# A change to a kernel

A Trainium2 kernel in Tile for eight cores. Each change is traced through the code before it is run; then its result is given, and at the end why.

## The inputs

From the reference program:

~~~python
kernel_name = 'mk_seq_preln_d2_jaxref_r4_dcb6ec'
~~~

The reference program's inputs, by name, type and shape, before any split over the cores:

~~~text
L0_attn_x: bfloat16 [16, 512, 256]
L0_attn_Wqkv: bfloat16 [256, 768]
L0_attn_Wout: bfloat16 [256, 256]
L0_ffn_Wr: bfloat16 [8, 256]
L0_ffn_br: bfloat16 [8]
L0_ffn_Wl1: bfloat16 [8, 256, 1024]
L0_ffn_bl1: bfloat16 [8, 1024]
L0_ffn_Wl2: bfloat16 [8, 512, 256]
L0_ffn_bl2: bfloat16 [8, 256]
L0_ffn_biases_N: bfloat16 [8]
L1_attn_Wq: bfloat16 [256, 256]
L1_attn_bq: bfloat16 [256]
L1_attn_Wk: bfloat16 [256, 256]
L1_attn_bk: bfloat16 [256]
L1_attn_Wv: bfloat16 [256, 256]
L1_attn_bv: bfloat16 [256]
L1_attn_Wo: bfloat16 [256, 256]
L1_attn_bo: bfloat16 [256]
L1_ffn_weight: bfloat16 [256, 256]
~~~

## The kernel

This version passes the check below. Parts that the changes do not touch are left out, as marked.

~~~python
import numpy as np
import ml_dtypes
from concourse import mybir
BF = mybir.dt.bfloat16
F32 = mybir.dt.float32
AF = mybir.ActivationFunctionType
ALU = mybir.AluOpType
AX = mybir.AxisListType
T = 512
NT = 4
D = 256
H = 16
E = 8
LIM = 60.0
LAG = 2
def input_shard_spec():
    return {"L0_attn_x": (("core_a", "core_b", "hbm"), None, None)}
def _tables():
    t = np.arange(T, dtype=np.float64)
    half = 8
# ... lines 21 to 32 left out
    ident = np.eye(128)
# ... lines 34 to 38 left out
    dup = np.kron(np.eye(4), np.block([[i16, i16], [i16, i16]]))
# ... lines 40 to 43 left out
def kernel(tc, ins, outs):
# ... lines 45 to 49 left out
    PE, DVE, ACT, POOL, SP = nc.tensor, nc.vector, nc.scalar, nc.gpsimd, nc.sync
    from contextlib import ExitStack
    with ExitStack() as st:
        cp = st.enter_context(tc.sbuf_pool(name="const", bufs=1))
        wk = st.enter_context(tc.sbuf_pool(name="work", bufs=2))
        ps_mm = st.enter_context(tc.psum_pool(name="psmm", bufs=8))
        def mmt(shape, dt=F32):
            return ps_mm.tile(shape, dt, name="mm", tag="mm")
        def rows(name, ap):
            return ap.rearrange("(k p) n -> p k n", p=128)
        xin = [cp.tile([128, NT, D], BF, name=f"xin{s}") for s in range(2)]
# ... lines 61 to 65 left out
        w1 = [cp.tile([128, 2, 1024], BF, name=f"w1_{e}") for e in range(E)]
        w2 = [cp.tile([128, 4, D], BF, name=f"w2_{e}") for e in range(E)]
# ... lines 68 to 72 left out
        bl2 = cp.tile([E, D], BF, name="bl2")
# ... lines 74 to 101 left out
        for e in range(2, E):
            SP.dma_start(out=w1[e][:], in_=ins["L0_ffn_Wl1"][e].rearrange("(k p) n -> p k n", p=128))
            SP.dma_start(out=w2[e][:], in_=ins["L0_ffn_Wl2"][e].rearrange("(k p) n -> p k n", p=128))
        ident, M12, M121, dup, ind = bt[:, 0:128], bt[:, 128:384], bt[:, 128:512], bt[:, 512:640], bt[:, 640:644]
        ind8 = bt[:, 644:652]
        M1, M2121 = bt[:, 128:256], bt[:, 256:512]
        ones16 = cp.tile([H, 1], F32, name="ones16")
        DVE.memset(ones16[:], 1.0)
        ok0 = cp.tile([8, 2], F32, name="ok0")
        ok = cp.tile([H, 2], F32, name="ok")
        flag = cp.tile([1, 1], mybir.dt.int32, name="flag")
        ones_r = cp.tile([1, 128], BF, name="ones_r")
        DVE.memset(ones_r[:], 1.0)
        nhalf = cp.tile([128, NT], F32, name="nhalf")
# ... lines 116 to 138 stand in the diff
                    DVE.bn_stats(st6[:, i], self.xs[:, tp * 2 + i])
                for i in range(2):
                    DVE.bn_aggr(self.mv[:, tp * 2 + i], st6[:, i])
# ... lines 142 to 156 stand in the diff
                tabq = tabk = ft[:, 0]
# ... lines 158 to 188 stand in the diff
                for w, src in ((0, q32), (1, kd)):
                    POOL.tensor_tensor(sq[:, w], src[:, c], src[:, c], ALU.mult)
            def norms(c):
                sq = sqs.pop(c)
                p = mmt([128, 2, 4, NT])
                for w in range(2):
                    for t in range(NT):
                        PE.matmul(p[:, w, :, t], lhsT=sq[:, w, t * 128 : (t + 1) * 128], rhs=ind, start=True, stop=True)
                DVE.tensor_reduce(nmax[:, :, c * 4 : c * 4 + 4], p[:], axis=AX.X, op=ALU.max)
            def verdict():
                p = mmt([H, 2, 128], BF)
                for w in range(2):
                    PE.transpose(p[:, w], nmax[:, w], ident)
                m2 = wk.tile([H, 2], F32, name="m2")
                DVE.tensor_reduce(m2[:], p[:], axis=AX.X, op=ALU.max)
                DVE.tensor_tensor(m2[:, 0:1], m2[:, 0:1], m2[:, 1:2], ALU.mult)
                DVE.tensor_scalar(ok[:, s : s + 1], m2[:, 0:1], (LIM / scale) ** 2, None, ALU.is_le)
            def rowmax():
                rm = wk.tile([128, NT, H], F32, name="rm", bufs=1)
                for h in range(H):
                    b, c = 32 * (h % 4), h // 4
                    for t in range(NT):
                        k0 = max(0, t - 1) * 128 if local else 0
                        n = (t + 1) * 128 - k0
                        p = mmt([128, T])
                        PE.matmul(p[:, 0:n], lhsT=q32[b : b + 32, c, t * 128 : (t + 1) * 128], rhs=kd[b : b + 32, c, k0 : k0 + n], start=True, stop=True, tile_position=(b, 0))
                        sc = wk.tile([128, T], F32, name="sc", tag="xf", bufs=1)
                        DVE.tensor_copy(sc[:, 0:n], p[:, 0:n])
                        POOL.affine_select(out=sc[:, n - 128 : n], in_=sc[:, n - 128 : n], pattern=[[-1, 128]], compare_op=ALU.is_ge, fill=-3.0e38, base=0, channel_multiplier=1)
                        if local and n > 128:
                            POOL.affine_select(out=sc[:, 0:128], in_=sc[:, 0:128], pattern=[[1, 128]], compare_op=ALU.is_ge, fill=-3.0e38, base=-1, channel_multiplier=-1)
                        DVE.tensor_reduce(rm[:, t, h : h + 1], sc[:, 0:n], axis=AX.X, op=ALU.max)
                DVE.tensor_scalar_mul(rm[:], rm[:], -1.0)
                hi = wk.tile([128, NT, 4, 32], BF, name="rmh", tag="sq", bufs=2)
                mT = wk.tile([128, 2, T], BF, name="rmT", bufs=1)
                DVE.memset(hi[:], 0.0)
                rm4 = rm[:][:, :, None, :].to_broadcast([128, NT, 4, H])
                for w in range(2):
                    DVE.tensor_copy(hi[:, :, :, 0:H], rm4)
                    p = mmt([128, T], BF)
                    for t in range(NT):
                        PE.transpose(p[:, t * 128 : (t + 1) * 128], hi[:, t].rearrange("p g h -> p (g h)"), ident)
# ... lines 231 to 265 stand in the diff
            def keep_causal(v, n):
                POOL.affine_select(out=v, in_=v, pattern=[[0, 2], [0, n], [1, 128]] if n > 1 else [[0, 2], [1, 128]], compare_op=ALU.is_ge, fill=0.0, base=0, channel_multiplier=-1)
# ... lines 268 to 276 stand in the diff
                        PE.matmul(o, lhsT=kd[b : b + 32, c, kb * 128 : (kb + 1) * 128], rhs=q32[b : b + 32, c, q0:q1], start=True, stop=not exact, tile_position=(b, 0))
                        if exact:
                            h = c * 4 + hp * 2 + r
                            sel = ident[b : b + 32, b + h : b + h + 1].to_broadcast([32, 128])
                            for w in range(2):
# ... lines 282 to 289 stand in the diff
                for r in range(2):
                    ACT.activation(pt[:, r, 0:ncol], scs[r][:, 0:ncol], AF.Exp, scale=scale)
# ... lines 292 to 302 stand in the diff
                    keep_window(v[:, :, 0:3:2], 2)
                    keep_causal(v[:, :, 1:4:2], 2)
                elif ncol == 384 and eng is DVE:
                    for r in range(2):
                        w = v[:, r, 0:3:2]
                        DVE.tensor_tensor(w, w, M1[:, None, :].to_broadcast([128, 2, 128]), ALU.mult)
                elif ncol == 384:
                    keep_causal(v[:, :, 0:3:2], 2)
# ... lines 311 to 340 stand in the diff
                    t = tp * 2 + i
# ... lines 342 to 489 stand in the diff
            ACT.activation(wqk0[:, k, :, :, 0:16], src, AF.Copy)
            ACT.activation(wqk0[:, k, :, :, 16:24], src[:, :, :, 8:16], AF.Copy, scale=-1.0)
            ACT.activation(wqk0[:, k, :, :, 24:32], src[:, :, :, 0:8], AF.Copy)
        wqk0f = wqk0[:].rearrange("p k w h j -> p k w (h j)")
        xa = [cp.tile([128, NT, D], F32, name=f"xa{s}") for s in range(2)]
        wrT = cp.tile([128, 2, E], BF, name="wrT")
        brb = cp.tile([128, 16], F32, name="brb")
        bl1T = cp.tile([128, E, 8], F32, name="bl1T")
        def prep_moe():
            p = mmt([128, 2, E], BF)
            for k in range(2):
                PE.transpose(p[:, k], wr_n[:, k * 128 : (k + 1) * 128], ident[0:E, 0:E])
            DVE.tensor_copy(wrT[:], p[:])
# ... lines 503 to 530 left out
        boe = cp.tile([128, D], F32, name="boe")
        scf = cp.tile([128, 3], F32, name="scf")
        wfT = cp.tile([128, 2, D], BF, name="wfT")
        def prep_l1():
            for i in range(4):
                for k in range(2):
# ... lines 537 to 539 left out
                    if i < 2:
                        ACT.activation(wqk1[:, k, i, :, 0:16], p[:].rearrange("p (h j) -> p h j", j=16), AF.Copy)
                        src = p[:].rearrange("p (h j two) -> p h j two", h=H, two=2)
                        dst = wqk1[:, k, i, :, 16:32].rearrange("p h (j two) -> p h j two", two=2)
# ... lines 544 to 552 left out
            yield
            p = mmt([128, 8], BF)
            PE.transpose(p[:], bqk_r[:].rearrange("p h j -> p (h j)"), ident[0:8, 0:8])
            DVE.tensor_copy(bqkT[:], p[:])
            p = mmt([128, 2], BF)
            PE.transpose(p[:], bk_n[:], ident[0:2, 0:2])
            DVE.tensor_copy(bkT[:], p[:])
            yield
            p = mmt([128, D])
            for k in range(2):
                PE.matmul(p[:], lhsT=bkT[:, k : k + 1].to_broadcast([128, 128]), rhs=wvo1[:, 1, k], start=(k == 0), stop=False)
# ... lines 564 to 569 stand in the diff
            POOL.memset(onesf[:], 1.0)
            yield
            p = mmt([128, 1])
            PE.matmul(p[:], lhsT=onesf[:], rhs=wab[:], start=True, stop=True)
            DVE.tensor_scalar(scf[:, 0:1], p[:], 1.0 / 65536.0, 1e-5, ALU.mult, ALU.max)
            DVE.tensor_scalar_mul(scf[:, 1:2], scf[:, 0:1], 0.5)
            DVE.tensor_scalar_mul(scf[:, 2:3], scf[:, 0:1], -0.5)
            yield
            t1 = cp.tile([128, 2, D], BF, name="t1")
            t2 = cp.tile([128, 2, D], BF, name="t2")
            DVE.tensor_scalar(t1[:], wf_n[:], scf[:, 1:2], None, ALU.is_gt)
            DVE.tensor_scalar(t2[:], wf_n[:], scf[:, 2:3], None, ALU.is_lt)
            DVE.tensor_tensor(t1[:], t1[:], t2[:], ALU.subtract)
            yield
            for k in range(2):
                p = mmt([128, D], BF)
                for o in range(2):
                    PE.transpose(p[:, o * 128 : (o + 1) * 128], t1[:, o, k * 128 : (k + 1) * 128], ident)
                ACT.activation(wfT[:, k], p[:], AF.Copy)
            yield
        mine = [cp.tile([128, NT * D], BF, name="mine0")] + [cp.tile([128, 2 * D + 16 * h], BF, name=f"mine1{h}") for h in range(2)]
        POOL.memset(mine[2][:, 2 * D :], 0.0)
# ... lines 592 to 603 stand in the diff
                    for k in range(2):
                        PE.matmul(p[:, i], lhsT=xT[:, k, t * 128 : (t + 1) * 128], rhs=wfT[:, k], start=(k == 0), stop=(k == 1))
                dst = mine[0][:, tp * 512 : tp * 512 + 512] if s == 0 else mine[1 + tp][:, 0:512]
                DVE.scalar_tensor_tensor(dst.rearrange("p (t d) -> p t d", d=D), p[:], scf[:, 0:1], xs[:, tp * 2 : tp * 2 + 2], ALU.mult, ALU.add)
                yield "ffn"
        GROUP = [list(range(8))]
        every = [nc.dram_tensor("every0", [8, 128, NT * D], BF, kind="Internal").ap()]
        every += [cp.tile([128, 8, 2 * D + 16 * h], BF, name=f"every1{h}")[:] for h in range(2)]
        ov = outs[0].rearrange("(r s) (t p) d -> s p r t d", s=2, p=128)
        def flags():
            p = mmt([1, 1])
# ... lines 615 to 618 left out
        def send(cc, j):
            cc.remote_dma_broadcast_einops(every[j], mine[j][:], remote_sem=cc.sems[j], repeat="R p f -> S R p f" if j == 0 else "R p f -> S p R f")
# ... lines 621 to 626 left out
        def collect(cc, j):
            cc.wait_inc(cc.sems[j], 16, acquire=[every[j]])
            store(j)
        def drain(gen, n=None):
            k = 0
            for _ in gen:
                k += 1
                if n is not None and k >= n:
                    return
        def until(gen, what, cnt=1):
            for y in gen:
                if y == what:
                    cnt -= 1
                    if cnt == 0:
                        return
        def w1s(m, n=8):
            for _ in range(n):
                next(m)
        def mix(m, a, first=True):
            if first:
                w1s(m)
            done = False
            k = 0
            while not done or k < 4:
                if not done:
                    done = next(a) == "norm"
                if k < 4:
                    next(m)
# ... lines 655 to 725 stand in the diff
                collect(cc, 2)
# ... lines 727 to 735 stand in the diff
                    send(cc, j)
                for j in range(3):
                    collect(cc, j)
~~~

## The check

Each version is built for the chip and then run in the instruction-level simulator with its race detector on. The run must end, and the outputs must be finite and agree with the reference within bounds. A version can fail by a data race, a semaphore race, a deadlock, NaN or inf, wrong values, a read of memory that it has not written, or a refusal by the build. The simulator fills memory that was never written with NaN and refuses most reads of bytes that still belong to an earlier tile. Tile gives a tile its slot at its first write; tiles of one tag take their slots in the order in which the code first writes them, while other ready work may be reordered; a deadlock over slots is found when the kernel is built. The race detector takes semaphore waits and drains, with what follows from them, as order. Queue order serves between TensorE's matmuls and transposes, except in the row-tile case below; on another engine it does not order a compute instruction's write after an earlier compute instruction's read, whatever the distance. It also counts as data races, when nothing orders them, two engines on one PSUM bank and 32-partition quadrant, reads included; two matmuls from different row tiles of one tiling mode into one bank and quadrant; and two Pool instructions in which different Q7 cores both read or both write the same 16 partitions, the cores being counted from each operand's start partition. A wait on an engine's compute instruction covers its earlier compute instructions. Most reads of SBUF or PSUM bytes last written under another tensor's name are refused, padding included.

## Change 1, to the kernel above

~~~diff
--- before.py
+++ after.py
@@ -116,23 +116,28 @@
         DVE.memset(nhalf[:], -0.5)
         etile = cp.tile([128, NT], F32, name="etile")
         DVE.memset(etile[:], float(np.exp(1.0)))
+        filler = cp.tile([128, T], BF, name="filler")
+        DVE.memset(filler[:], 0.0)
+        keep_warm = [True]
+        def warm(out):
+            if keep_warm[0]:
+                PE.matmul(out, lhsT=filler[:, 0:128], rhs=filler[:, 0 : out.shape[1]], start=True, stop=True)
+        p = mmt([128, T])
+        for _ in range(10):
+            warm(p[:])
         def transp_half(src, xT, tp):
             pt = mmt([128, 2, 256], BF)
             for i in range(2):
                 for k in range(2):
-                    PE.transpose(pt[:, k, i * 128 : (i + 1) * 128], src[:, tp * 2 + i, k * 128 : (k + 1) * 128], ident)
+                    PE.transpose(pt[:, k, i * 128 : (i + 1) * 128], src[:, i, k * 128 : (k + 1) * 128], ident)
             DVE.tensor_copy(xT[:, :, tp * 256 : (tp + 1) * 256], pt[:])
-        def transp(src, name):
-            xT = wk.tile([128, 2, T], BF, name=name, bufs=1)
-            for tp in range(2):
-                transp_half(src, xT, tp)
-            return xT
         class Norm:
             def __init__(self, xs):
                 self.xs = xs
-                self.mv = wk.tile([128, NT, 2], F32, name="mv", bufs=3)
-                self.rstd = wk.tile([128, NT], F32, name="rstd", bufs=3)
-                self.xn = wk.tile([128, NT, D], BF, name="xn")
+                self.mv = wk.tile([128, NT, 2], F32, name="mv", bufs=5)
+                self.rstd = wk.tile([128, NT], F32, name="rstd", bufs=5)
+                self.xT = wk.tile([128, 2, T], BF, name="xT", bufs=3)
+                self.xn = {}
             def moments(self, tp):
                 st6 = wk.tile([128, 2, 6], F32, name="st6", bufs=4)
                 for i in range(2):
@@ -142,15 +147,20 @@
                 r = self.rstd[:, tp * 2 : tp * 2 + 2]
                 DVE.tensor_scalar_add(r, self.mv[:, tp * 2 : tp * 2 + 2, 1], 1e-5)
                 POOL.tensor_tensor(r, r, nhalf[:, 0:2], ALU.pow)
-            def scale(self, tp, o=None):
-                o = self.xn if o is None else o
-                for t in (tp * 2, tp * 2 + 1):
-                    DVE.tensor_scalar(o[:, t], self.xs[:, t], self.mv[:, t, 0:1], self.rstd[:, t : t + 1], ALU.subtract, ALU.mult)
+            def scale(self, tp):
+                self.xn[tp] = o = wk.tile([128, 2, D], BF, name="xn", bufs=5)
+                for i in range(2):
+                    t = tp * 2 + i
+                    DVE.tensor_scalar(o[:, i], self.xs[:, t], self.mv[:, t, 0:1], self.rstd[:, t : t + 1], ALU.subtract, ALU.mult)
             def transposed(self, tp):
-                if tp == 0:
-                    self.xT = wk.tile([128, 2, T], BF, name="xT", bufs=3)
-                transp_half(self.xn, self.xT, tp)
-                return self.xT
+                transp_half(self.xn[tp], self.xT, tp)
+            def steps(self, tp):
+                self.moments(tp)
+                yield "mom"
+                self.scale(tp)
+                yield "ln"
+                self.transposed(tp)
+                yield "xT"
         def attn(s, layer, xs, xo, mask_eng, exact=False):
             if layer == 0:
                 wqk, wv, wo, bias, scale, local = wqk0f, wqkv[:, :, 512:768], wout, None, 0.25, True
@@ -158,31 +168,39 @@
             else:
                 wqk, wv, wo, bias, scale, local = wqk1f, wvo1[:, 0], wvo1[:, 1], bqkT, 1.0 / 16.0, False
                 tabq, tabk = ft[:, 1], ft[:, 2]
-            ln = Norm(xs)
-            va = wk.tile([128, NT, H, 17], BF, name="va")
-            for tp in range(2):
-                ln.moments(tp)
-                yield "mom"
-                ln.scale(tp)
-                if bias is not None:
-                    for t in (tp * 2, tp * 2 + 1):
-                        POOL.tensor_tensor(xs[:, t], xs[:, t], boe[:], ALU.add)
+            ln = va = q32 = kt = kd = on = nmax = oT = mT = None
+            guard = layer == 1 and not exact
+            def pre(tp):
+                nonlocal ln, va, q32, kt, kd, on, nmax, oT
                 if tp == 0:
+                    ln = Norm(xs)
+                yield from ln.steps(tp)
+                if tp == 0:
+                    va = wk.tile([128, NT, H, 17], BF, name="va")
+                    q32 = wk.tile([128, 4, T], BF, name="q32")
+                    kt = wk.tile([128, 4, T], BF, name="kt", bufs=1)
+                    kd = wk.tile([128, 4, T], BF, name="kd")
+                    on = wk.tile([128, NT, D], BF, name="on")
+                    oT = wk.tile([128, 2, T], BF, name="oT")
+                    if guard:
+                        nmax = wk.tile([128, 2, H], BF, name="nmax")
                     POOL.memset(va[:, :, :, 16:17], 1.0)
-                yield "ln"
-                xT = ln.transposed(tp)
-                p = mmt([128, 2, D])
-                for i in range(2):
-                    t = tp * 2 + i
-                    for k in range(2):
-                        PE.matmul(p[:, i], lhsT=xT[:, k, t * 128 : (t + 1) * 128], rhs=wv[:, k], start=(k == 0), stop=(k == 1))
-                ACT.activation(va[:, tp * 2 : tp * 2 + 2, :, 0:16], p[:].rearrange("p i (h j) -> p i h j", j=16), AF.Copy)
-                yield "xT"
-            q32 = wk.tile([128, 4, T], BF, name="q32")
-            kt = wk.tile([128, 4, T], BF, name="kt", bufs=1)
-            kd = wk.tile([128, 4, T], BF, name="kd")
-            on = wk.tile([128, NT, D], BF, name="on")
-            nmax = wk.tile([128, 2, H], BF, name="nmax")
+                proj(0, tp)
+                yield "p0"
+                dupk(0, tp)
+                yield "d0"
+                vproj(tp)
+                yield "v"
+                proj(1, tp)
+                yield "p1"
+                dupk(1, tp)
+                if exact:
+                    for c in (2, 3):
+                        proj(c, tp)
+                        dupk(c, tp)
+                yield "d1"
+            def half(tp):
+                return slice(tp * 256, tp * 256 + 256)
             sqs = {}
             def squares(c):
                 sqs[c] = sq = wk.tile([128, 2, T], BF, name="sq", tag="sq", bufs=2)
@@ -231,35 +249,31 @@
                     DVE.tensor_copy(mT[:, w], p[:])
                     DVE.tensor_tensor(rm[:], rm[:], hi[:, :, 0, 0:H], ALU.subtract)
                 return mT
-            def proj(c, which=(0, 1)):
-                for dst, tab, w in [((kt, tabk, 1), (q32, tabq, 0))[i] for i in which]:
-                    p = mmt([128, T])
+            def proj(c, tp):
+                for dst, tab, w in ((kt, tabk, 1), (q32, tabq, 0)):
+                    p = mmt([128, 256])
                     for k in range(2):
-                        PE.matmul(p[:], lhsT=wqk[:, k, w, c * 128 : (c + 1) * 128], rhs=xT[:, k], start=(k == 0), stop=(k == 1))
+                        PE.matmul(p[:], lhsT=wqk[:, k, w, c * 128 : (c + 1) * 128], rhs=ln.xT[:, k, half(tp)], start=(k == 0), stop=(k == 1))
                     if bias is None:
-                        DVE.tensor_tensor(dst[:, c], p[:], tab, ALU.mult)
+                        DVE.tensor_tensor(dst[:, c, half(tp)], p[:], tab[:, half(tp)], ALU.mult)
                     else:
-                        DVE.scalar_tensor_tensor(dst[:, c], p[:], bias[:, w * 4 + c : w * 4 + c + 1], tab, ALU.add, ALU.mult)
-            def dupk(c):
-                p = mmt([128, T])
-                PE.matmul(p[:], lhsT=dup, rhs=kt[:, c], start=True, stop=True)
-                ACT.activation(kd[:, c], p[:], AF.Copy)
-            proj(0)
-            dupk(0)
-            yield "pre"
-            guard = layer == 1 and not exact
-            if guard:
-                squares(0)
-            if exact:
-                for c in range(1, 4):
-                    proj(c)
-                    dupk(c)
-                mT = rowmax()
+                        DVE.scalar_tensor_tensor(dst[:, c, half(tp)], p[:], bias[:, w * 4 + c : w * 4 + c + 1], tab[:, half(tp)], ALU.add, ALU.mult)
+            def dupk(c, tp):
+                p = mmt([128, 256])
+                PE.matmul(p[:], lhsT=dup, rhs=kt[:, c, half(tp)], start=True, stop=True)
+                ACT.activation(kd[:, c, half(tp)], p[:], AF.Copy)
+            def vproj(tp):
+                p = mmt([128, 2, D])
+                for i in range(2):
+                    t = tp * 2 + i
+                    for k in range(2):
+                        PE.matmul(p[:, i], lhsT=ln.xT[:, k, t * 128 : (t + 1) * 128], rhs=wv[:, k], start=(k == 0), stop=(k == 1))
+                ACT.activation(va[:, tp * 2 : tp * 2 + 2, :, 0:16], p[:].rearrange("p i (h j) -> p i h j", j=16), AF.Copy)
             if local:
                 groups = [[[(0, 0, 256, 0), (1, 128, 256, 256)]], [[(1, 256, 384, 0), (2, 256, 512, 128), (3, 384, 512, 384)]]]
             else:
                 groups = [[[(0, 0, 256, 0), (1, 128, 256, 256)]], [[(0, 256, 512, 0), (1, 256, 512, 256)], [(2, 256, 512, 0), (3, 384, 512, 256)]]]
-            steps = [(half, c, hp, gi) for half in range(2) for c in range(4) for hp in range(2) for gi in range(len(groups[half]))]
+            steps = [(hf, c, hp, gi) for hf in range(2) for c in range(4) for hp in range(2) for gi in range(len(groups[hf]))]
             scq = {}
             ocs = {}
             ptiles = {}
@@ -268,9 +282,9 @@
             def keep_window(v, n):
                 POOL.affine_select(out=v, in_=v, pattern=[[0, 2], [0, n], [-1, 128]] if n > 1 else [[0, 2], [-1, 128]], compare_op=ALU.is_ge, fill=0.0, base=-1, channel_multiplier=1)
             def scores(i):
-                half, c, hp, gi = steps[i]
+                hf, c, hp, gi = steps[i]
                 scs = [mmt([128, T]) for r in range(2)]
-                for kb, q0, q1, col in groups[half][gi]:
+                for kb, q0, q1, col in groups[hf][gi]:
                     for r in range(2):
                         b = 32 * (hp * 2 + r)
                         o = scs[r][:, col : col + q1 - q0]
@@ -282,8 +296,8 @@
                                 PE.matmul(o, lhsT=sel, rhs=mT[b : b + 32, w, q0:q1], start=False, stop=w == 1, tile_position=(b, 0))
                 scq[i] = scs
             def probs(i):
-                half, c, hp, gi = steps[i]
-                g = groups[half][gi]
+                hf, c, hp, gi = steps[i]
+                g = groups[hf][gi]
                 ncol = g[-1][3] + g[-1][2] - g[-1][1]
                 scs = scq.pop(i)
                 pt = wk.tile([128, 2, T], BF, name="pt", tag="pt", bufs=9)
@@ -292,11 +306,11 @@
                 eng = DVE if mask_eng == "dve" or (mask_eng == "both" and hp == 0) or (i >= len(steps) - 2 and not exact) else POOL
                 v = pt[:].rearrange("p r (n m) -> p r n m", m=128)
                 if local and eng is DVE:
-                    m = (M121, M2121)[half]
+                    m = (M121, M2121)[hf]
                     for r in range(2):
                         DVE.tensor_tensor(pt[:, r, 0:256], pt[:, r, 0:256], m[:, 0:256], ALU.mult)
                         DVE.tensor_tensor(pt[:, r, 256:ncol], pt[:, r, 256:ncol], m[:, 0 : ncol - 256], ALU.mult)
-                elif local and half == 0:
+                elif local and hf == 0:
                     keep_causal(v[:, :, 0:3:2], 2)
                     keep_window(v[:, :, 1], 1)
                 elif local:
@@ -311,30 +325,30 @@
                 for r in range(2):
                     for kb, q0, q1, col in g:
                         for qb in range(q0 // 128, q1 // 128):
-                            ptiles[half, c, hp, r, kb, qb] = (pt[:, r], col + qb * 128 - q0)
+                            ptiles[hf, c, hp, r, kb, qb] = (pt[:, r], col + qb * 128 - q0)
             def values(i):
-                half, c, hp, gi = steps[i]
-                if (half, c) not in ocs:
-                    ocs[half, c] = mmt([128, 2, 4, 17])
-                oc = ocs[half, c]
+                hf, c, hp, gi = steps[i]
+                if (hf, c) not in ocs:
+                    ocs[hf, c] = mmt([128, T])
+                warm(ocs[hf, c][:, 136:T])
+                oc = ocs[hf, c][:, 0:136].rearrange("p (q h j) -> p q h j", q=2, h=4)
                 for r in range(2):
                     hl = hp * 2 + r
                     for q in range(2):
-                        qb = half * 2 + q
-                        kbs = [kb for kb in range(NT) if (half, c, hp, r, kb, qb) in ptiles]
+                        qb = hf * 2 + q
+                        kbs = [kb for kb in range(NT) if (hf, c, hp, r, kb, qb) in ptiles]
                         for j, kb in enumerate(kbs):
-                            ptt, col = ptiles[half, c, hp, r, kb, qb]
+                            ptt, col = ptiles[hf, c, hp, r, kb, qb]
                             PE.matmul(oc[:, q, hl], lhsT=ptt[:, col : col + 128], rhs=va[:, kb, c * 4 + hl], start=(j == 0), stop=(j == len(kbs) - 1))
                 if hp == 1:
                     rec = wk.tile([128, 2, 4], F32, name="rec")
                     DVE.reciprocal(rec[:], oc[:, :, :, 16])
                     DVE.tensor_tensor(
-                        on[:, half * 2 : half * 2 + 2, c * 64 : (c + 1) * 64].rearrange("p t (h j) -> p t h j", j=16),
+                        on[:, hf * 2 : hf * 2 + 2, c * 64 : (c + 1) * 64].rearrange("p t (h j) -> p t h j", j=16),
                         oc[:, :, :, 0:16],
                         rec[:][:, :, :, None].to_broadcast([128, 2, 4, 16]),
                         ALU.mult,
                     )
-            oT = wk.tile([128, 2, T], BF, name="oT")
             def output(tp):
                 p = mmt([128, 2, D])
                 for i in range(2):
@@ -342,148 +356,159 @@
                     for k in range(2):
                         PE.matmul(p[:, i], lhsT=oT[:, k, t * 128 : (t + 1) * 128], rhs=wo[:, k], start=(k == 0), stop=(k == 1))
                 DVE.tensor_tensor(xo[:, tp * 2 : tp * 2 + 2], p[:], xs[:, tp * 2 : tp * 2 + 2], ALU.add)
-            scores(0)
-            if not exact:
-                proj(1)
-                dupk(1)
-            yield "sc0"
-            pend = []
-            for i, (half, c, hp, gi) in enumerate(steps):
-                if i + 1 < len(steps):
-                    scores(i + 1)
-                if not exact and i in (0, 1, 2, 3):
-                    proj(2 + i // 2, [i % 2])
-                probs(i)
-                if not exact and i in (2, 4):
-                    dupk(1 + i // 2)
-                if guard and i in (4, 8, 12):
-                    squares(i // 4)
-                if guard and i in (3, 7, 11, 15):
-                    norms(i // 4)
-                if guard and i == 18:
-                    verdict()
-                while pend and pend[0] + LAG <= i:
+            def main():
+                nonlocal mT
+                if exact:
+                    mT = rowmax()
+                scores(0)
+                yield "sc0"
+                pend = []
+                for i, (hf, c, hp, gi) in enumerate(steps):
+                    if i + 1 < len(steps):
+                        scores(i + 1)
+                    if not exact and i in (0, 2, 8, 10):
+                        proj(2 + i % 8 // 2, i // 8)
+                    probs(i)
+                    if not exact and i in (1, 3, 9, 11):
+                        dupk(2 + i % 8 // 2, i // 8)
+                    if bias is not None and i in (1, 2, 9, 10):
+                        t = (i - 1) % 8 + i // 8 * 2
+                        POOL.tensor_tensor(xs[:, t], xs[:, t], boe[:], ALU.add)
+                    if guard and i in (8, 11, 14, 17):
+                        squares((i - 8) // 3)
+                    if guard and i in (11, 14, 17, 20):
+                        norms((i - 11) // 3)
+                    if guard and i == 21:
+                        verdict()
+                    while pend and pend[0] + LAG <= i:
+                        values(pend.pop(0))
+                    if gi == len(groups[hf]) - 1:
+                        pend.append(i)
+                    if i == 10:
+                        transp_half(on[:, 0:2], oT, 0)
+                    if i == 11:
+                        output(0)
+                    yield "exp"
+                while pend:
                     values(pend.pop(0))
-                if gi == len(groups[half]) - 1:
-                    pend.append(i)
-                if i == 10:
-                    transp_half(on, oT, 0)
-                if i == 11:
-                    output(0)
-                yield "exp"
-            while pend:
-                values(pend.pop(0))
-                yield "val"
-            transp_half(on, oT, 1)
-            yield "oT"
-            output(1)
-            yield "out"
-        def router(xT, xloT):
-            p = mmt([128, NT, E])
-            for t in range(NT):
+                    yield "val"
+                transp_half(on[:, 2:4], oT, 1)
+                yield "oT"
+                output(1)
+                yield "out"
+            return pre(0), pre(1), main()
+        def router(xT, xloT, tp):
+            shp = [128, 2, E]
+            p = mmt(shp)
+            for i in range(2):
                 n = 0
-                for src in (xT, xloT):
+                for src, o in ((xT, tp * 256), (xloT, 0)):
                     for k in range(2):
-                        PE.matmul(p[:, t], lhsT=src[:, k, t * 128 : (t + 1) * 128], rhs=wrT[:, k], start=(n == 0), stop=(n == 3))
+                        PE.matmul(p[:, i], lhsT=src[:, k, o + i * 128 : o + (i + 1) * 128], rhs=wrT[:, k], start=(n == 0), stop=(n == 3))
                         n += 1
-            shp = [128, NT, E]
             l = wk.tile(shp, F32, name="lg")
             lb = wk.tile(shp, F32, name="lb")
             DVE.tensor_tensor(l[:], p[:], brb[:, None, 0:8].to_broadcast(shp), ALU.add)
             DVE.tensor_tensor(lb[:], l[:], brb[:, None, 8:16].to_broadcast(shp), ALU.add)
-            m8 = wk.tile([128, NT, 8], F32, name="m8")
-            i8 = wk.tile([128, NT, 8], mybir.dt.uint32, name="i8")
-            for t in range(NT):
+            m8 = wk.tile([128, 2, 8], F32, name="m8")
+            i8 = wk.tile([128, 2, 8], mybir.dt.uint32, name="i8")
+            for t in range(2):
                 DVE.max(m8[:, t], lb[:, t])
-            for t in range(NT):
+            for t in range(2):
                 DVE.max_index(i8[:, t], m8[:, t], lb[:, t])
-            fi = wk.tile([128, NT, 2], F32, name="fi")
+            yield
+            fi = wk.tile([128, 2, 2], F32, name="fi")
             DVE.tensor_copy(fi[:], i8[:, :, 0:2])
             o1 = wk.tile(shp, F32, name="o1")
             o2 = wk.tile(shp, F32, name="o2")
             io = iota8[:, None, :].to_broadcast(shp)
             DVE.tensor_tensor(o1[:], io, fi[:, :, 0:1].to_broadcast(shp), ALU.is_equal)
             DVE.tensor_tensor(o2[:], io, fi[:, :, 1:2].to_broadcast(shp), ALU.is_equal)
-            DVE.tensor_tensor(lb[:], o2[:], o1[:], ALU.subtract)
-            DVE.tensor_tensor(l[:], l[:], lb[:], ALU.mult)
-            w = wk.tile([128, NT], F32, name="lm")
+            POOL.tensor_tensor(lb[:], o2[:], o1[:], ALU.subtract)
+            POOL.tensor_tensor(l[:], l[:], lb[:], ALU.mult)
+            yield
+            w = wk.tile([128, 2], F32, name="lm")
             DVE.reduce_sum(w[:], l[:], axis=AX.X)
-            POOL.tensor_tensor(w[:], etile[:], w[:], ALU.pow)
-            yield
-            DVE.tensor_scalar_add(w[:], w[:], 1.0)
+            POOL.tensor_tensor(w[:], etile[:, 0:2], w[:], ALU.pow)
+            POOL.tensor_scalar_add(w[:], w[:], 1.0)
+            yield
             DVE.reciprocal(w[:], w[:])
             ew = wk.tile(shp, F32, name="ew")
-            DVE.tensor_tensor(lb[:], lb[:], w[:][:, :, None].to_broadcast(shp), ALU.mult)
-            DVE.tensor_tensor(ew[:], o2[:], lb[:], ALU.subtract)
+            POOL.tensor_tensor(lb[:], lb[:], w[:][:, :, None].to_broadcast(shp), ALU.mult)
+            POOL.tensor_tensor(ew[:], o2[:], lb[:], ALU.subtract)
             ewb = wk.tile(shp, BF, name="ewb")
-            DVE.tensor_copy(ewb[:], ew[:])
+            POOL.tensor_copy(ewb[:], ew[:])
             yield ew
-            pT = mmt([E, T], BF)
-            for t in range(NT):
+            pT = mmt([E, 256], BF)
+            for t in range(2):
                 PE.transpose(pT[:, t * 128 : (t + 1) * 128], ewb[:, t], ident)
-            ewT = wk.tile([E, T], BF, name="ewT")
+            ewT = wk.tile([E, 256], BF, name="ewT")
             DVE.tensor_copy(ewT[:], pT[:])
             yield ewT
         def moe(s, xs):
-            ln = Norm(xs)
-            for tp in range(2):
-                ln.moments(tp)
-                yield "mom"
-                ln.scale(tp)
-                yield "ln"
-                xT = ln.transposed(tp)
-                yield "xT"
-            hi = ln.xn
-            ew = rt = None
-            for g in range(E // 2):
-                hs = []
-                for e in (2 * g, 2 * g + 1):
-                    h = wk.tile([128, 4, T], BF, name="h")
-                    hs.append(h)
-                    for c in range(4):
-                        ab = [mmt([128, T]) for _ in range(2)]
-                        for i in range(2):
-                            for k in range(2):
-                                PE.matmul(ab[i][:], lhsT=w1[e][:, k, i * 512 + c * 128 : i * 512 + (c + 1) * 128], rhs=xT[:, k], start=(k == 0), stop=(k == 1))
-                        sl = wk.tile([128, T], BF, name="sl", bufs=3)
-                        ACT.activation(sl[:], ab[0][:], AF.Silu, bias=bl1T[:, e, c : c + 1])
-                        DVE.scalar_tensor_tensor(h[:, c], ab[1][:], bl1T[:, e, 4 + c : 5 + c], sl[:], ALU.add, ALU.mult)
-                        if e == 0 and c == 1:
-                            xf = wk.tile([128, NT, D], F32, name="xf", bufs=1)
-                            for tp in range(2):
-                                ln.scale(tp, xf)
-                            lo = wk.tile([128, NT, D], BF, name="xlo", bufs=1)
-                            for t in range(NT):
-                                POOL.tensor_tensor(lo[:, t], xf[:, t], hi[:, t], ALU.subtract)
-                        if e == 1 and c == 0:
-                            xloT = transp(lo, "xloT")
-                        if e == 1 and c == 1:
-                            rt = router(xT, xloT)
-                            next(rt)
-                        if e == 1 and c == 3:
-                            ew = next(rt)
-                        if e == 4 and c == 0:
-                            ewT = next(rt)
-                        yield "w1"
-                if g == 2:
-                    for tp in range(2):
-                        p = mmt([128, 2, D])
-                        for i in range(2):
-                            t = tp * 2 + i
-                            PE.matmul(p[:, i], lhsT=ewT[:, t * 128 : (t + 1) * 128], rhs=bl2[:], start=True, stop=True)
-                        DVE.tensor_tensor(xs[:, tp * 2 : tp * 2 + 2], p[:], xs[:, tp * 2 : tp * 2 + 2], ALU.add)
-                es = (2 * g, 2 * g + 1)
-                for e, tp in [(e, tp) for tp in range(2) for e in es] if g == 3 else [(e, tp) for e in es for tp in range(2)]:
-                    h = hs[e % 2]
-                    p = mmt([128, 2, D])
-                    for i in range(2):
-                        t = tp * 2 + i
-                        for c in range(4):
-                            PE.matmul(p[:, i], lhsT=h[:, c, t * 128 : (t + 1) * 128], rhs=w2[e][:, c], start=(c == 0), stop=(c == 3))
-                    for i in range(2):
-                        t = tp * 2 + i
-                        DVE.scalar_tensor_tensor(xs[:, t], p[:, i], ew[:, t, e : e + 1], xs[:, t], ALU.mult, ALU.add)
-                    yield "w2"
+            ln = None
+            def pre(tp):
+                nonlocal ln
+                if tp == 0:
+                    ln = Norm(xs)
+                yield from ln.steps(tp)
+            def main():
+                for tp in range(2):
+                    hi = ln.xn[tp]
+                    rt = None
+                    for g in range(2):
+                        hs = []
+                        for e in range(4 * g, 4 * g + 4):
+                            h = wk.tile([128, 4, 256], BF, name="h", bufs=6)
+                            hs.append(h)
+                            for c in range(4):
+                                ab = mmt([128, 2, 256])
+                                for i in range(2):
+                                    for k in range(2):
+                                        PE.matmul(ab[:, i], lhsT=w1[e][:, k, i * 512 + c * 128 : i * 512 + (c + 1) * 128], rhs=ln.xT[:, k, tp * 256 : tp * 256 + 256], start=(k == 0), stop=(k == 1))
+                                sl = wk.tile([128, 256], BF, name="sl", bufs=4)
+                                ACT.activation(sl[:], ab[:, 0], AF.Silu, bias=bl1T[:, e, c : c + 1])
+                                DVE.scalar_tensor_tensor(h[:, c], ab[:, 1], bl1T[:, e, 4 + c : 5 + c], sl[:], ALU.add, ALU.mult)
+                                n = e * 4 + c
+                                if n == 0:
+                                    xf = wk.tile([128, 2, D], F32, name="xf", bufs=1)
+                                    lo = wk.tile([128, 2, D], BF, name="xlo", bufs=1)
+                                    nb = wk.tile([128, 2], F32, name="nb")
+                                    DVE.scalar_tensor_tensor(nb[:], ln.mv[:, tp * 2 : tp * 2 + 2, 0], -1.0, ln.rstd[:, tp * 2 : tp * 2 + 2], ALU.mult, ALU.mult)
+                                if n in (1, 3):
+                                    i = n // 2
+                                    t = tp * 2 + i
+                                    ACT.activation(xf[:, i], xs[:, t], AF.Identity, bias=nb[:, i : i + 1], scale=ln.rstd[:, t : t + 1])
+                                    POOL.tensor_tensor(lo[:, i], xf[:, i], hi[:, i], ALU.subtract)
+                                if n == 6:
+                                    xloT = wk.tile([128, 2, 256], BF, name="xloT", bufs=1)
+                                    transp_half(lo, xloT, 0)
+                                if n == 8:
+                                    rt = router(ln.xT, xloT, tp)
+                                    next(rt)
+                                if n in (9, 11):
+                                    next(rt)
+                                if n == 14:
+                                    ew = next(rt)
+                                if n == 20:
+                                    ewT = next(rt)
+                                yield "w1"
+                        if g == 1:
+                            p = mmt([128, 2, D])
+                            for i in range(2):
+                                PE.matmul(p[:, i], lhsT=ewT[:, i * 128 : (i + 1) * 128], rhs=bl2[:], start=True, stop=True)
+                            DVE.tensor_tensor(xs[:, tp * 2 : tp * 2 + 2], p[:], xs[:, tp * 2 : tp * 2 + 2], ALU.add)
+                        for e in range(4 * g, 4 * g + 4):
+                            h = hs[e % 4]
+                            p = mmt([128, 2, D])
+                            for i in range(2):
+                                for c in range(4):
+                                    PE.matmul(p[:, i], lhsT=h[:, c, i * 128 : (i + 1) * 128], rhs=w2[e][:, c], start=(c == 0), stop=(c == 3))
+                            for i in range(2):
+                                t = tp * 2 + i
+                                DVE.scalar_tensor_tensor(xs[:, t], p[:, i], ew[:, i, e : e + 1], xs[:, t], ALU.mult, ALU.add)
+                            yield "w2"
+            return pre(0), pre(1), main()
         wqk0 = cp.tile([128, 2, 2, H, 32], BF, name="wqk0")
         for k in range(2):
             src = wqkv[:, k, 0:512].rearrange("p (w h j) -> p w h j", w=2, j=16)
@@ -564,6 +589,7 @@
             PE.matmul(p[:], lhsT=ones_r[:], rhs=bo_r[:], start=False, stop=True)
             DVE.tensor_copy(boe[:], p[:])
             yield
+        def prep_ffn():
             wab = cp.tile([128, 1], F32, name="wab")
             DVE.tensor_reduce(wab[:], wf_n[:].rearrange("p k n -> p (k n)"), axis=AX.X, op=ALU.add, apply_absolute_value=True)
             onesf = cp.tile([128, 128], F32, name="onesf")
@@ -592,12 +618,8 @@
         def ffn(s, xs):
             ln = Norm(xs)
             for tp in range(2):
-                ln.moments(tp)
-                yield "mom"
-                ln.scale(tp)
-                yield "ln"
-                xT = ln.transposed(tp)
-                yield "xT"
+                yield from ln.steps(tp)
+                xT = ln.xT
                 p = mmt([128, 2, D])
                 for i in range(2):
                     t = tp * 2 + i
@@ -655,71 +677,66 @@
                     k += 1
         ENGINES = {mybir.EngineType.Activation, mybir.EngineType.PE, mybir.EngineType.DVE, mybir.EngineType.Pool}
         with tc.manual_schedule(engines=ENGINES):
-            a0 = attn(0, 0, xin[0], xa[0], "both")
-            b0 = attn(1, 0, xin[1], xa[1], "both")
-            a1 = attn(0, 1, xa[0], xa[0], "pool")
-            b1 = attn(1, 1, xa[1], xa[1], "both")
-            ma, mb = moe(0, xa[0]), moe(1, xa[1])
+            a0p, a0q, a0 = attn(0, 0, xin[0], xa[0], "both")
+            b0p, b0q, b0 = attn(1, 0, xin[1], xa[1], "both")
+            a1p, a1q, a1 = attn(0, 1, xa[0], xa[0], "pool")
+            b1p, b1q, b1 = attn(1, 1, xa[1], xa[1], "both")
+            map_, maq, ma = moe(0, xa[0])
+            mbp, mbq, mb = moe(1, xa[1])
             fa, fb = ffn(0, xa[0]), ffn(1, xa[1])
-            pl1 = prep_l1()
+            pl1, pf = prep_l1(), prep_ffn()
             def run(*gens):
                 for g in gens:
                     next(g)
-            def w1p(n=8):
+            def side(m, n, *gens):
+                gens = list(gens)
                 for _ in range(n):
-                    next(ma)
-                    next(pl1, None)
-            until(a0, "sc0")
-            run(b0, b0)
+                    next(m)
+                    if gens:
+                        g = gens.pop(0)
+                        if g is not None:
+                            next(g, None)
+                assert not gens
+            run(a0p, a0p, a0q, a0p, a0q, a0p, a0p, a0q, a0)
+            run(a0p, b0p, a0p, b0p, a0p)
             prep_moe()
-            run(a0)
+            run(a0, a0q, a0, a0q, a0, a0q, a0, a0q, a0)
             bound0()
-            run(a0, a0, a0, a0, a0, a0, a0)
-            run(a0, a0, a0, a0)
-            until(b0, "sc0")
-            run(a0, ma, a0, ma, a0, b0, ma, a0)
-            run(b0, a0, b0, a0, b0, a0, b0, a0, b0, ma, b0, ma, b0, b0, ma)
-            w1s(ma)
-            run(ma, b0, ma, b0, ma, b0, ma, b0)
-            w1p()
-            run(ma, b0, mb, ma, b0, mb, ma, b0, mb, ma, b0)
-            w1p(1)
-            run(b0)
-            w1p(1)
-            run(b0)
-            w1p(1)
-            run(b0)
-            w1p(2)
-            run(mb)
-            w1p(1)
-            run(mb)
-            w1p(2)
-            run(mb, ma, ma, ma, ma)
-            w1p()
+            run(a0q, a0, b0p, a0, b0q, a0, b0q, a0, b0p, a0, b0q, a0, b0p, a0, b0p, map_, a0, b0p, map_, a0, b0p, map_, a0)
+            run(a0, b0)
+            run(b0, a0, b0, a0, b0, a0, b0, a0, b0, maq)
+            keep_warm[0] = False
+            side(ma, 16, None, None, maq, None, None, maq, None, None, b0q, None, b0q, None, b0q, None, b0q)
+            run(ma, b0, b0q, ma, b0, ma, b0, ma, b0, b0)
+            side(ma, 16, None, pl1, pl1, pl1, pl1, pl1, pl1, pl1, pl1)
+            run(ma, b0, ma, b0, ma, b0, mbp, ma, b0, mbp, b0, b0)
+            side(ma, 16, mbp, b0, pl1, b0, pl1, b0, pl1, b0, None, mbq, pl1, mbq, pl1, mbq, pl1, a1p)
             drain(pl1)
-            run(ma, ma, a1, mb, ma, a1, mb, ma, mb, a1, a1, mb, a1, mb, a1, mb)
-            drain(ma)
-            until(a1, "sc0")
-            run(mb, mb)
-            run(a1, mb, a1, mb, a1, a1, mb, a1, a1, mb)
-            for _ in range(2):
-                w1s(mb)
-                run(a1, mb, a1, mb, a1, a1, mb, a1, a1, mb)
-            w1s(mb)
-            run(mb, a1, mb, a1, b1, mb, a1, b1, mb, b1, a1, b1, a1, b1, a1, b1)
-            drain(mb)
-            until(b1, "sc0")
-            run(b1, a1, b1, a1, b1, a1, b1, fa, b1, fa, fa, b1, fa, b1, fa, fa, b1, fa, fa)
+            run(ma, a1p, ma, a1p, ma, a1p, ma)
+            side(ma, 16, None, a1p, None, None, a1p, None, a1p, None, a1p, None, a1)
+            run(ma, a1, ma, a1, ma, a1, a1, ma, a1)
+            side(mb, 16, a1q, None, a1q, None, a1q, None, a1q, None, a1q, None, a1q, None, a1q, None, a1q)
+            run(a1, mb, a1, mb, a1, a1, mb, a1, mb)
+            side(mb, 16, None, pf, None, pf, None, pf, None, pf)
+            drain(pf)
+            run(a1, mb, a1, mb, a1, a1, mb, a1, mb, a1)
+            side(mb, 16, b1p, None, b1p, None, None, b1p, None, b1p, None, b1p, None, b1p, None, b1p, None, b1p)
+            run(a1, mb, a1, mb, a1, a1, mb, a1, a1, mb, a1)
+            side(mb, 16)
+            run(a1, mb, b1, mb, a1, b1, mb, a1, b1, mb, a1, b1)
+            keep_warm[0] = True
+            run(b1q, b1, b1q, b1, fa, b1q, b1, fa, b1q, b1, fa, b1q, b1q, fa, b1q, fa, b1q, b1, fa, b1, fa, fa)
         with tc.collective(replica_groups=GROUP, shared_outs=every, sems=3) as cc:
             with tc.manual_schedule(engines=ENGINES):
                 send(cc, 0)
-                run(b1, b1, b1, b1, b1, fb, b1, fb, b1, fb, b1, fb)
+                run(b1, b1, b1, b1, fb, b1, fb, b1, fb, b1, fb)
                 collect(cc, 0)
                 send(cc, 1)
                 run(b1, b1, b1, b1)
+                collect(cc, 1)
+                run(b1, b1)
                 flags()
-                collect(cc, 1)
-                run(b1, b1, b1)
+                run(b1)
                 drain(b1)
                 drain(fb)
                 send(cc, 2)
@@ -727,9 +744,9 @@
         DVE.tensor_reduce(flag[:], every[2][0:1, :, 2 * D], axis=AX.X, op=ALU.max)
         with tc.If(nc.values_load(flag[0:1, 0:1], min_val=0, max_val=1) > 0):
             for s in range(2):
-                drain(attn(s, 0, xin[s], xa[s], "pool", exact=True))
-                drain(moe(s, xa[s]))
-                drain(attn(s, 1, xa[s], xa[s], "pool", exact=True))
+                for gens in (attn(s, 0, xin[s], xa[s], "pool", exact=True), moe(s, xa[s]), attn(s, 1, xa[s], xa[s], "pool", exact=True)):
+                    for g in gens:
+                        drain(g)
                 drain(ffn(s, xa[s]))
             with tc.collective(replica_groups=GROUP, shared_outs=every, sems=3) as cc:
                 for j in range(3):
~~~

### Trace

1. The hunks in order.
 - Hunk 1: adds `filler` and `warm`, ten warm matmuls into one "mm" PSUM tile, and makes `transp_half` take a two-tile source.
 - Norm: mv/rstd get bufs=5, xT is per Norm (bufs=3), xn is per half (bufs=5), and `steps` has three yields.
 - attn: returns `pre(0), pre(1), main()`. Projections and `dupk` work on 256-column halves, and `kt` keeps bufs=1.
 - scores/probs/values: `half` becomes `hf`; the oc tile becomes a full bank with a warm part.
 - main: proj(2..3) and dupk(2..3) of both halves move to i in (0,2,8,10) and (1,3,9,11). The boe add moves here.
 - router/moe: per half; h has bufs=6.
 - prep_ffn is split off from prep_l1.
 - The issue order of all generators is rewritten. The fallback drains the new tuples.

2. `warm` in values. `warm(ocs[hf, c][:, 136:T])` writes 376 columns with start=True from a bf16 filler that is memset first. Does it damage the accumulation in columns 0:136? PSUM rules of the Trainium skill: a first matmul clears bits over the whole bank, not data. Each (hl, q) chain is finished within one values call, and warm precedes the chains. The hp=0 results are complete when the hp=1 warm clears bits, so their data stay. Both writers are TensorE with full-height row tiles. No damage.

3. Yield counts. `pre` yields mom, ln, xT, p0, d0, v, p1, d1: eight. Layer-0 `main` has 8+8 steps, so sc0, 16 exp, 2 val, oT, out: 21. The n-th `next` of a0 for n from 2 to 17 runs i = n-2.

4. Do scores see projected data? Layer 0: scores(4) (c=2, half 0) is issued at i=3, after proj(2,0) at 0 and dupk(2,0) at 1. scores(6) is at i=5, after dupk(3,0) at 3. scores(12) is at i=11, after dupk(2,1) at 9; scores(14) at i=13 follows dupk(3,1) at 11. The indices give `2 + i % 8 // 2`: 0→2, 2→3, 8→2, 10→3, and `i // 8` is the half. All right.

5. boe: t = (i-1)%8 + i//8*2 gives 0, 1, 2, 3 for i=1, 2, 9, 10. output(0) at i=11 reads tiles 0 and 1 after that, and output(1) comes at the end. For layer 1, a1q has eight entries in the side call with mb's first w1 group, by which time a1 has passed sc0 and five exp steps (i=0..4). So the norm of tiles 2 and 3 is before i=9. Closed.

6. First schedule lines. `run(a0p, a0p, a0q, a0p, a0q, a0p, a0p, a0q, a0)`: a0p 5, a0q 3, a0 1 (sc0). `run(a0p, b0p, a0p, b0p, a0p)`: a0p 8, b0p 2 (mom, ln). `run(a0, a0q, a0, a0q, a0, a0q, a0, a0q, a0)`: a0 now 6, so i=0..4 are issued; a0q 7.

7. The long line: `run(a0q, a0, b0p, a0, b0q, a0, b0q, a0, b0p, a0, ...`. a0q 8. Then a0 i=5; b0p third (xT); a0 i=6; b0q; a0 i=7; b0q; a0 i=8; b0p fourth; a0 i=9; b0q; a0 i=10; b0p fifth; a0 i=11.

8. What does the fourth b0p do? After `yield from ln.steps(tp)` it makes `kt = wk.tile([128, 4, T], BF, name="kt", bufs=1)` and runs `proj(0, tp)`. This writes `DVE.tensor_tensor(dst[:, c, half(tp)], ...)` with dst = kt. So b0's kt gets its first write here, directly after a0 i=8. There is one slot of tag kt. Is a0's kt finished by then?

9. a0's kt: proj(2,1) wrote it at i=8. Still to be issued are dupk(2,1) at i=9, which reads kt[:, 2, 256:512], proj(3,1) at i=10, which writes kt[:, 3, 256:512], and dupk(3,1) at i=11. Their code stands after the fourth b0p. Release of a0's kt depends on all of them, the last being the PE read at i=11.

10. Is there a cycle? The DVE write of b0's kt waits for the release of a0's kt. The region is in `tc.manual_schedule(engines=ENGINES)` with DVE and PE named, so their work keeps the written order. The DVE write of proj(3,1) stands behind the blocked DVE write of b0. The dupk(3,1) read needs that write. So the release waits on an instruction queued behind the waiter. PE closes it again: `dupk(0, tp)` of the fifth b0p reads b0's kt and stands before dupk(3,1) of a0 at i=11. No second slot exists to break it.

11. Could the old form of kt have made this harmless? Before, a0's proj calls ended at i=3 and dupk(3) at i=4. b0's first projection came with `until(b0, "sc0")` after eleven further a0 steps, i=0..10, so a0's kt was already dead. The new i=8..11 uses lengthen its life, while b0p is moved earlier. The single buffer fitted only the old order.

12. Are q32, kd, va and on (bufs=2) also in trouble? a0 and b0 take two slots; a1 comes after a0's 21st step (a1p's fourth step is after the mb pre calls), and b1 after b0's end. Those fit. The "sq" tag is used only with guard outside exact mode.

13. Remaining schedule. map_ first follows a0 i=11, where `output(0)` wrote xa tiles 0 and 1. maq follows a0's 21st next. ma gets four times 16 w1 and 4 w2. Side lists are within 16 entries. `drain(pl1)` stands before a1p's projection. h needs four per group, released by the w2 calls before the next group. No further block is seen; the yields of prep_l1 are partly in lines left out, but the drain covers them.

14. PSUM "mm" with 8 slots: between yields each attn holds 2 score tiles and at most 1 oc, so two hold 6. A new score pair makes 8 and the older pair is freed by exps on ACT that wait for nothing later. No cycle appears there.

15. Weighing: the kt cycle is fixed by the written order, does not depend on timing, and is met in scheduling before any simulation of values or races. The one doubt is whether DVE and PE could be reordered under the manual schedule, which the name and engine list speak against. The forecast is a slot deadlock found at the build.

Verdict before the run: it deadlocks (chance of passing: 6 in 100).

### Result

The version deadlocked.

~~~text
concourse.bass_interp.DeadlockException: Deadlock detected!
Tile kt_593 (needed by I-601, InstTensorTensor from kernel.py::258) is waiting for a slot of tag 'kt' (without tag= or offset=, a tile's tag is its name) of pool 'work' (bufs=1); all of that tag's slots are held by kt_255.
Tile mm_661 (needed by I-662, InstMatmult from kernel.py::124) is waiting for a slot of tag 'mm' (without tag= or offset=, a tile's tag is its name) of pool 'psmm' (bufs=8); all of that tag's slots are held by mm_583, mm_598, mm_602, mm_632, mm_638, mm_639, mm_646, mm_650.
If the tiles on a line above must be live at the same time, raise bufs= for their tag or give some of them another tag.
Core 0, ins I-605, InstTensorTensor from kernel.py::258 deadlocked waiting for instruction I-601, InstTensorTensor from kernel.py::258 to start in instruction I-605
Core 0, ins I-630, InstReciprocal from kernel.py::345 deadlocked waiting for instruction I-605, InstTensorTensor from kernel.py::258 to start in instruction I-630
Core 0, ins I-631, InstTensorTensor from kernel.py::346 deadlocked waiting for instruction I-630, InstReciprocal from kernel.py::345 to complete in instruction I-631
Core 0, ins I-637, InstTensorCopy from kernel.py::133 deadlocked waiting for instruction I-631, InstTensorTensor from kernel.py::346 to start in instruction I-637
Core 0, ins I-649, InstTensorTensor from kernel.py::258 deadlocked waiting for instruction I-637, InstTensorCopy from kernel.py::133 to start in instruction I-649
Core 0, ins I-653, InstTensorTensor from kernel.py::258 deadlocked waiting for instruction I-649, InstTensorTensor from kernel.py::258 to start in instruction I-653
Core 0, ins I-657, InstTensorTensor from kernel.py::311 deadlocked waiting for instruction I-653, InstTensorTensor from kernel.py::258 to start in instruction I-657
Core 0, ins I-658, InstTensorTensor from kernel.py::312 deadlocked waiting for instruction I-657, InstTensorTensor from kernel.py::311 to start in instruction I-658
[cut]
~~~

## Trying a fix

Steps 8 to 10 found it: I-601, line 258, is `proj(0, 0)` of b0 wanting kt_593 while a0 holds kt_255. I-649 and I-653 are the products of a0's `proj(3, 1)`, queued behind it. The mm_661 line follows from this stall. The message is cut. A repair needs separate slots for short-lived kt pieces.

~~~diff
--- before.py
+++ after.py
@@ -169,8 +169,9 @@
                 wqk, wv, wo, bias, scale, local = wqk1f, wvo1[:, 0], wvo1[:, 1], bqkT, 1.0 / 16.0, False
                 tabq, tabk = ft[:, 1], ft[:, 2]
-            ln = va = q32 = kt = kd = on = nmax = oT = mT = None
+            ln = va = q32 = kd = on = nmax = oT = mT = None
+            kts = {}
             guard = layer == 1 and not exact
             def pre(tp):
-                nonlocal ln, va, q32, kt, kd, on, nmax, oT
+                nonlocal ln, va, q32, kd, on, nmax, oT
                 if tp == 0:
                     ln = Norm(xs)
@@ -179,5 +180,4 @@
                     va = wk.tile([128, NT, H, 17], BF, name="va")
                     q32 = wk.tile([128, 4, T], BF, name="q32")
-                    kt = wk.tile([128, 4, T], BF, name="kt", bufs=1)
                     kd = wk.tile([128, 4, T], BF, name="kd")
                     on = wk.tile([128, NT, D], BF, name="on")
@@ -251,15 +251,16 @@
                 return mT
             def proj(c, tp):
-                for dst, tab, w in ((kt, tabk, 1), (q32, tabq, 0)):
+                kts[c, tp] = kt = wk.tile([128, 256], BF, name="kt", bufs=4)
+                for dst, tab, w in ((kt[:], tabk, 1), (q32[:, c, half(tp)], tabq, 0)):
                     p = mmt([128, 256])
                     for k in range(2):
                         PE.matmul(p[:], lhsT=wqk[:, k, w, c * 128 : (c + 1) * 128], rhs=ln.xT[:, k, half(tp)], start=(k == 0), stop=(k == 1))
                     if bias is None:
-                        DVE.tensor_tensor(dst[:, c, half(tp)], p[:], tab[:, half(tp)], ALU.mult)
+                        DVE.tensor_tensor(dst, p[:], tab[:, half(tp)], ALU.mult)
                     else:
-                        DVE.scalar_tensor_tensor(dst[:, c, half(tp)], p[:], bias[:, w * 4 + c : w * 4 + c + 1], tab[:, half(tp)], ALU.add, ALU.mult)
+                        DVE.scalar_tensor_tensor(dst, p[:], bias[:, w * 4 + c : w * 4 + c + 1], tab[:, half(tp)], ALU.add, ALU.mult)
             def dupk(c, tp):
                 p = mmt([128, 256])
-                PE.matmul(p[:], lhsT=dup, rhs=kt[:, c, half(tp)], start=True, stop=True)
+                PE.matmul(p[:], lhsT=dup, rhs=kts.pop((c, tp))[:], start=True, stop=True)
                 ACT.activation(kd[:, c, half(tp)], p[:], AF.Copy)
             def vproj(tp):
~~~

Each kt piece now lives only from one `proj` to its `dupk`. A sequence of pre and main steps leaves few pieces open, and four slots cover them. Space falls from 4096 to 2048 bytes per partition. The counts of the schedule line up for the other tags. What remains open is a hidden fault: the mm slots with two attentions interleaved, the untried per-half router on Pool, or a race in the long new order. Chance of passing: 80 in 100.

The patched version passed the check.

The run confirms that the cause was right and that the new schedule holds no further fault the check can see; the patched version was not run on a chip. The patch cures the fault. Every kt piece lasts from its `proj` to its `dupk`, and at most two are open in the written order, so four slots suffice. It gives up nothing of the change, and no other printed tag needs the same mending. Short-lived pieces are not the only repair: by the printed order, `bufs=2` on the old kt tile would also break this cycle, for 4096 bytes more per partition. That variant was not run, and the printed lines do not show whether it fits.

## Why change 1 failed

Tile's slot rule decides the case: when all slots of a tag are held, a first write waits until an earlier tile of the tag is released, and under the manual schedule each named engine keeps the written order. With one slot, b0's first kt write on DVE waits for the release of a0's kt, and that release needs the kt write of a0's `proj(3, 1)`, which stands behind it on DVE. The kernel before the change had no such cycle: a0's last kt use was `dupk(3)` at i=4, long before b0's first projection.

On a chip. The build stops while the instructions are being ordered, so no program exists and nothing reaches a chip.

The trace in hindsight. Steps 7 to 10 decided it.

Step 11 is false in "after eleven further a0 steps, i=0..10": the old lines give 1+7+4 = 12, i=0..11. Step 12 is false in "used only with guard outside exact mode": `rowmax`, run in exact mode, takes `tag="sq"` for rmh. Step 14's tally leaves out projection and transposition tiles; the message shows all eight mm slots held.

PE likely stopped at the warm matmul of a0's i=10, before the dupk that step 10 names; the DVE cycle suffices. The deadlock settles step 15's doubt about reordering. Step 13 rests partly on left-out lines, but the patched version keeps that schedule and passes.

To carry over. When a change interleaves generators that share a tag, find each first write that meets all of the tag's slots held, and list the remaining reads and writes of the tile whose release it needs. It deadlocks if one of them stands behind that write in its engine's fixed order, or depends on work that does. If all of them are written before it, this tag is safe; a later use on another engine is harmless as long as nothing it needs waits for that write.
